# A change to a kernel

A Trainium2 kernel in raw Bass. Each change is traced through the code before it is run; then its result is given, and at the end why.

## The inputs

From the reference program:

~~~python
kernel_name = 'mk_sandwich_d1_jaxref_r4_2e3101'
~~~

The reference program's inputs, by name, type and shape:

~~~text
L0_attn_x: float32 [2, 1024, 1024]
L0_attn_Wq: float32 [1024, 1024]
L0_attn_Wk: float32 [256, 1024]
L0_attn_Wv: float32 [256, 1024]
L0_attn_Wo: float32 [1024, 1024]
L0_ffn_gate_Wq: int32 [2752, 512]
L0_ffn_up_Wq: int32 [2752, 512]
L0_ffn_down_Wq: int32 [1024, 1376]
L0_ffn_gate_scale: float32 [2752, 16]
L0_ffn_gate_zero: float32 [2752, 16]
L0_ffn_up_scale: float32 [2752, 16]
L0_ffn_up_zero: float32 [2752, 16]
L0_ffn_down_scale: float32 [1024, 43]
L0_ffn_down_zero: float32 [1024, 43]
~~~

## The kernel

This version passes the check below. Parts that the changes do not touch are left out, as marked.

~~~python
import numpy as np
import concourse.bass as bass
from concourse import mybir
from contextlib import ExitStack
F32 = mybir.dt.float32
F16 = mybir.dt.float16
BF16 = mybir.dt.bfloat16
I32 = mybir.dt.int32
ACT = mybir.ActivationFunctionType
ALU = mybir.AluOpType
AX = mybir.AxisListType
P = 128
BATCH, T, E = 2, 1024, 1024
TOK = BATCH * T
NT = TOK // P
NC = E // P
HEADS, KVH, DH = 32, 8, 32
GQ = HEADS // KVH
UT = T // P
QW = GQ * P
HALF = DH // 2
GW = 2 * P
NPAIR = HEADS // 8 + 1
TB = 512
NTB = TOK // TB
# ... lines 26 to 32 left out
MS = 2.0 ** 15
HS = 2.0 ** -45
SV, SK, SQ, SO, SG, SU, SD = 0, 1, 2, 6, 7, 8, 9
# ... lines 36 to 38 left out
def wait(eng, sem, value):
    if isinstance(value, int) and value <= 0:
        return
    eng.wait_ge(sem, value)
def apart(eng, sem):
    eng.sem_inc(sem, 1)
def loop(eng, first, last, body):
    body(first)
    if last - first > 1:
        with eng.Fori(first + 1, last) as r:
            body(r)
    body(last)
N_GROUPS, N_WO, N_EARLY = 6, 4, 3
FFN_AT, LOAD_Z_AT = (4, 9, 14), (3, 8, 13)
UNITS, BB, QB = 2 * KVH, 36, 6
HB = QB // 2
# ... lines 55 to 61 stand in the diff
    return l * (l + 1) // 2
def tile_of(s):
# ... lines 64 to 79 left out
def load_unit(sp, K, u):
    b, r = place_of(u)
    for row, hl in ((0, 0), (DH, 1), (2 * DH, 0)):
        src = K.q_dram[hl, r * P:(r + 1) * P, b * T:(b + 1) * T].rearrange("(h d) n -> d h n", h=GQ)
        sp.dma_start(K.qst[u % 3][row:row + DH, :, :], src).then_inc(K.ld_in[u % 3], 16)
    for row, hl in ((0, 0), (DH, 0), (2 * DH, 1)):
        sp.dma_start(K.kst[u % 3][row:row + DH, :], K.k_dram[hl, r * DH:(r + 1) * DH, b * T:(b + 1) * T])\
            .then_inc(K.ld_in[u % 3], 16)
def store_rows(sp, K, u):
    for hl in range(2):
        sp.dma_start(K.qst[u % 3][96 + hl:97 + hl, :, :], K.mrow[hl * 32:(hl + 1) * 32, :]).then_inc(K.rows_in, 16)
def multiply_for_max(nc, pe, K, bank, G):
    u, s = divmod(G, BB)
    l, kt = tile_of(s), key_tile(s)
    if s == 0:
        pe.wait_ge(K.ld_in[u % 3], (u // 3 + 1) * 96)
    wait(pe, K.m_red, G - M_RING + 1)
    diagonal = s == base(l)
    if diagonal:
        nc.tensor.matmul(bank, K.identb[:], K.maskb[:], start=True, stop=False, skip_group_check=True)
    for h in range(GQ):
        last = nc.tensor.matmul(bank[:, h * P:(h + 1) * P], K.qst[u % 3][0:96, h, l * P:(l + 1) * P],
                                K.kst[u % 3][0:96, kt * P:(kt + 1) * P],
                                start=not diagonal, stop=True, skip_group_check=True)
    last.then_inc(K.m_mm, 1)
def greatest_of_block(nc, dve, K, bank, G):
    u, s = divmod(G, BB)
    l = tile_of(s)
    dve.wait_ge(K.m_mm, G + 1)
    if s == 0:
        wait(dve, K.m_all, u)
    nc.vector.tensor_reduce(K.mpart[:, :, l, s - base(l)], bank.rearrange("p (h c) -> p h c", h=GQ), AX.X, ALU.max)\
        .then_inc(K.m_red, 1)
def greatest_of_unit(nc, dve, K, u):
    dve.wait_ge(K.m_red, (u + 1) * BB)
    nc.vector.tensor_reduce(K.negm[:], K.mpart[:].rearrange("p h t k -> p (h t) k"), AX.X, ALU.max, negate=True)\
        .then_inc(K.m_all, 1)
    dve.wait_ge(K.m_all, u + 1)
    wait(dve, K.rows_t, u)
    nc.vector.tensor_scalar(K.maug[:, 0, :], K.negm[:], 1.0 / MS, None, ALU.mult).then_inc(K.maug_hi, 1)
    dve.wait_ge(K.maug_hi, u + 1)
    nc.vector.scalar_tensor_tensor(K.maug[:, 1, :], K.negm[:], 1.0 / MS, K.maug[:, 0, :], ALU.mult, ALU.subtract)\
        .then_inc(K.maug_ok, 1)
def turn_rows(nc, K, bank):
    nc.tensor.transpose(bank.bitcast(F16)[0:2 * GQ * UT, 0:P], K.maug[:].rearrange("p x n -> p (x n)"), K.ident[:])\
# ... lines 125 to 130 stand in the diff
        ps = lambda n, s, d: ctx.enter_context(nc.psum_tensor("a_" + n, s, d))
        sem = lambda n: ctx.enter_context(nc.semaphore("a_" + n))
        whl = [K.weights[:, g, :, :, :] for g in range(N_GROUPS)]
# ... lines 134 to 149 stand in the diff
        tmp1 = sb("tmp1", [P, 8], F32)
        tmp2 = sb("tmp2", [P, 3], F32)
        st6 = sb("st6", [P, 2, 2, 6], F32)
        mv = sb("mv", [P, 2, 2], F32)
        ve = sb("ve", [P, 2], F32)
        sd = sb("sd", [P, 2], F32)
        rs = sb("rs", [P, 2], F32)
        XP = ps("xp", [P, NC, P], F32)
        VP = [ps(f"vp{i}", [P, TB], F32) for i in range(2)]
        PR = [[ps(f"pr{i}{h}", [P, TB], F32) for h in range(2)] for i in range(2)]
        x_in = [sem(f"x_in{i}") for i in range(3)]
        w_in = [sem(f"w_in{i}") for i in range(2)]
        tab_in, z_in = sem("tab_in"), sem("z_in")
        const_ok = sem("const_ok")
        stats, var_ok, std_ok, rstd_ok, xn_ok = (sem(n) for n in ("stats", "var_ok", "std_ok", "rstd_ok", "xn_ok"))
        tr_ok, hi_ok, lo_ok = sem("tr_ok"), sem("hi_ok"), sem("lo_ok")
        w_max, w_row, w_top, w_all = (sem(n) for n in ("w_max", "w_row", "w_top", "w_all"))
        chain, sc_ok = sem("chain"), sem("sc_ok")
# ... lines 168 to 185 stand in the diff
        def gathered(g):
            return PR[1][1] if g < N_EARLY else VP[0]
# ... lines 188 to 193 left out
        def _(sp):
            def load_x(n):
                wait(sp, tr_ok, n - 2)
                sp.dma_start(xin[:, n % 3, :], xv[n]).then_inc(x_in[n % 3], 16)
            def load_w(g):
                if 2 <= g < N_GROUPS + 2:
                    wait_group(sp, g - 2)
                elif g >= N_GROUPS + 2:
                    sp.wait_ge(w_max, g - 1)
                if g < N_GROUPS:
                    src = wqkv[g]
                else:
                    src = wo[:, (g - N_GROUPS) * NC * GW:(g - N_GROUPS + 1) * NC * GW]
                sp.dma_start(wraw[:, g % 2, :], src).then_inc(w_in[g % 2], 16)
# ... lines 208 to 222 stand in the diff
            load_w(1)
            load_x(2)
            load_x(3)
            sp.dma_start(tab[:], tables).then_inc(tab_in, 16)
# ... lines 227 to 230 left out
            for k, t, j in pairs():
                if k < 2:
                    load_w(k + 4)
                elif k < 6:
                    load_w(k + 4)
                n = next_tile(k)
                if n is not None and n + 2 < NT:
                    load_x(n + 2)
                if k == 10:
                    for i in range(2):
                        sp.wait_ge(r_out[i], 64 * ((STORED + 1 - i) // 2))
                    sp.wait_ge(w_max, N_GROUPS + N_WO)
# ... lines 243 to 256 stand in the diff
            nc.gpsimd.memset(K.ident[:], 0.0).then_inc(const_ok, 1)
            nc.gpsimd.memset(K.identb[:], 0.0).then_inc(const_ok, 1)
            nc.gpsimd.memset(K.maskb[:], 0.0).then_inc(const_ok, 1)
            pool.wait_ge(const_ok, 4)
            for m in (ident32, K.ident, K.identb):
                nc.gpsimd.affine_select(out=m[:], in_=m[:], compare_op=ALU.not_equal, fill=1.0, base=0,
                                        pattern=[[-1, P]], channel_multiplier=1).then_inc(const_ok, 1)
            nc.gpsimd.affine_select(out=K.maskb[:], in_=K.maskb[:], compare_op=ALU.is_ge, fill=MASKED, base=0,
                                    pattern=[[0, GQ], [-1, P]], channel_multiplier=1).then_inc(const_ok, 1)
            nc.gpsimd.memset(ones[:], 1.0).then_inc(const_ok, 1)
            pool.wait_ge(const_ok, 9)
            nc.gpsimd.memset(K.kst01[96:98, :, :], MS).then_inc(const_ok, 1)
            pool.wait_ge(const_ok, 10)
            nc.gpsimd.memset(K.mpart[:], MASKED).then_inc(const_ok, 1)
            def low(g):
                pool.wait_ge(w_scaled, g)
                nc.gpsimd.tensor_tensor(whl[g][:, 1, :, :], wraw[:, g % 2, :].rearrange("p (c n) -> p c n", c=NC),
                                        whl[g][:, 0, :, :], ALU.subtract).then_inc(lo_pool, 1)
# ... lines 275 to 289 stand in the diff
            def link(ins):
                links[0] += 1
                ins.then_inc(chain, 1)
                dve.wait_ge(chain, links[0])
            def statistics(n):
# ... lines 295 to 301 left out
                nc.vector.tensor_scalar(ve[:, k:k + 1], mv[:, k, 1:2], EPS, None, ALU.add).then_inc(var_ok, 1)
            def normalise(n):
                i, k = n % 3, n % 2
                dve.wait_ge(std_ok, n + 1)
                nc.vector.reciprocal(rs[:, k:k + 1], sd[:, k:k + 1]).then_inc(rstd_ok, 1)
                dve.wait_ge(rstd_ok, n + 1)
                nc.vector.tensor_scalar(xin[:, i, :], xin[:, i, :], mv[:, k, 0:1], rs[:, k:k + 1],
                                        ALU.subtract, ALU.mult).then_inc(xn_ok, 1)
            def low(n):
                dve.wait_ge(hi_ok, n + 1)
                nc.vector.tensor_tensor(K.xT[:, 1, :, n * P:(n + 1) * P], XP[:], K.xT[:, 0, :, n * P:(n + 1) * P],
                                        ALU.subtract).then_inc(lo_ok, 1)
# ... lines 314 to 326 left out
            def scales(a, b, g):
# ... lines 328 to 331 left out
                nc.vector.tensor_scalar(K.sc[:, a:b].bitcast(I32), ebits[:, a:b], -1.0, float(268 << 23),
                                        ALU.mult, ALU.add).then_inc(sc_ok, 1)
                link(nc.vector.tensor_scalar(K.inv[:, a:b].bitcast(I32), ebits[:, a:b], float(14 << 23), None,
                                             ALU.subtract))
            def weight_low(g):
                dve.wait_ge(w_hi, g + 1)
# ... lines 338 to 353 stand in the diff
                    .then_inc(z_step, 1)
                dve.wait_ge(z_step, 2 * m + 1)
                nc.vector.scalar_tensor_tensor(zab[:], zab[:], 15.0, zs[:, 0, :], ALU.add, ALU.mult)\
# ... lines 357 to 399 left out
            for k, t, j in pairs():
# ... lines 401 to 407 left out
                if k + 3 < N_GROUPS:
                    highest(k + 3)
                    scales(k + 3, k + 4, k + 3)
                if k == LAST_PAIR:
                    constants()
                if k == LAST_PAIR + 1 - NPAIR:
# ... lines 414 to 422 stand in the diff
                    ffn_bound(FFN_AT.index(k))
                if k == FFN_AT[2]:
                    dve.wait_ge(w_max, N_GROUPS + N_WO)
# ... lines 426 to 433 stand in the diff
                k = n % 2
                act.wait_ge(var_ok, n + 1)
                wait(act, rstd_ok, n - 1)
                nc.scalar.activation(sd[:, k:k + 1], ve[:, k:k + 1], ACT.Sqrt, scale=XS ** -2).then_inc(std_ok, 1)
            def high(n):
                act.wait_ge(tr_ok, n + 1)
                nc.scalar.activation(K.xT[:, 0, :, n * P:(n + 1) * P], XP[:], ACT.Copy).then_inc(hi_ok, 1)
            def weight_high(g):
                act.wait_ge(sc_ok, g + 1)
                raw = wraw[:, g % 2, :].rearrange("p (c n) -> p c n", c=NC)
                nc.scalar.activation(whl[g][:, 0, :, :], raw, ACT.Copy, scale=K.sc[:, g:g + 1]).then_inc(w_hi, 1)
                if g >= 1:
                    act.wait_ge(w_hi, g + 1)
                    nc.scalar.activation(raw, raw, ACT.Copy, scale=K.sc[:, g:g + 1]).then_inc(w_scaled, 1)
# ... lines 448 to 457 stand in the diff
            weight_high(0)
            deviation(2)
# ... lines 460 to 469 left out
            for k, t, j in pairs():
                n = next_tile(k)
                if n is not None:
# ... lines 473 to 487 stand in the diff
            def gather(g):
                if g < N_GROUPS:
# ... lines 490 to 492 left out
                wait(pe, sc_ok, g)
                if g >= N_EARLY:
                    pe.wait_ge(v_out, 4 if g < N_GROUPS else NT)
                src = own[:, g:g + 1] if g < N_GROUPS else own[:, SO:SD + 1]
                nc.tensor.transpose(gathered(g)[0:1 if g < N_GROUPS else 4, 0:P], src, ident32[:]).then_inc(w_row, 1)
# ... lines 498 to 505 left out
            def transposes(n):
# ... lines 507 to 510 left out
                last.then_inc(tr_ok, 1)
            def values(n):
# ... lines 513 to 516 left out
                for c in range(NC):
                    for a, b in ((0, 0), (0, 1), (1, 0)):
                        last = nc.tensor.matmul(VP[n % 2][:, 0:GW], K.xT[:, a, c, n * P:(n + 1) * P], whl[0][:, b, c, :],
                                                start=(c == 0 and a == b), stop=(c == NC - 1 and a == 1))
                last.then_inc(v_mm, 1)
            def project(k, t, j):
                if t == 0:
                    wait_group(pe, j + 1)
                if k == 1:
                    pe.wait_ge(sc_ok, N_EARLY)
# ... lines 527 to 538 stand in the diff
                                                    start=(c == 0 and a == b), stop=(c == NC - 1 and a == 1))
                last.then_inc(p_mm, 1)
            transposes(0)
# ... lines 542 to 554 left out
            for k, t, j in pairs():
# ... lines 556 to 558 left out
                elif k == 17:
                    gather(N_GROUPS)
                elif k == 18:
                    broadcast(N_GROUPS)
# ... lines 563 to 565 left out
                if k + 3 < N_GROUPS:
                    broadcast(k + 3)
# ... lines 568 to 584 stand in the diff
        cu = K.work[:, RING * QW:RING * QW + 2 * T].rearrange("p (b n) -> p b n", b=2)
        den = K.work[:, RING * QW + 2 * T:RING * QW + 3 * T]
        rden = K.work[:, RING * QW + 3 * T:RING * QW + 4 * T]
# ... lines 588 to 594 stand in the diff
        d_flat, d_inv, d_dram, d_in = sem("d_flat"), sem("d_inv"), sem("d_dram"), sem("d_in")
        norm_ok, c_hi, c_lo = sem("norm_ok"), sem("c_hi"), sem("c_lo")
        wo_hi, wo_lo = sem("wo_hi"), sem("wo_lo")
        l_inv, l_cu, l_hi, l_lo = sem("l_inv"), sem("l_cu"), sem("l_hi"), sem("l_lo")
        FINAL = UNITS - 1
        block = ctx.enter_context(nc.Block())
        LAST = NQUADS + 1
        def context_of(u, half):
# ... lines 603 to 613 left out
        def _(sp):
            def load(u):
                wait(sp, st_done, (u - 2) * BB)
                load_unit(sp, K, u)
            def rows(u):
                sp.wait_ge(rows_out, u + 1)
                wait(sp, st_done, (u - 2) * BB)
                store_rows(sp, K, u)
            def flatten(u):
                sp.wait_ge(den_ok, (u + 1) * 4)
                wait(sp, d_inv, u)
                for h in range(GQ):
                    sp.dma_start(den32[h * 32:(h + 1) * 32, :], den[h * DH:h * DH + 1, :]).then_inc(d_flat, 16)
            def spread(u):
                sp.wait_ge(d_inv, u + 1)
                sp.dma_start(K.den_dram[u].rearrange("(p n) -> p n", p=P), rden32[:]).then_inc(d_dram, 16)
                sp.wait_ge(d_dram, (u + 1) * 16)
                wait(sp, norm_ok, u)
# ... lines 632 to 640 stand in the diff
                    flatten(u - 1)
                    if u + 2 < UNITS:
                        load(u + 2)
                    spread(u - 1)
                if u + 1 < UNITS:
                    rows(u + 1)
# ... lines 647 to 653 stand in the diff
                    pe.wait_ge(rows_in, (u + 1) * 32)
                wait(pe, exp_done, G - ST_RING + 1)
                kt = key_tile(s)
                nc.tensor.matmul(ST[G % ST_RING][:], K.kst[u % 3][0:98, kt * P:(kt + 1) * P],
                                 K.qst[u % 3][0:98, :, l * P:(l + 1) * P], start=True, stop=True).then_inc(st_done, 1)
            def weigh(G, u, s):
                l = tile_of(s)
                bank = u * 4 + l // 2
                first, final = s == base(l) and l % 2 == 0, s == base(l + 1) - 1 and l % 2 == 1
# ... lines 663 to 668 stand in the diff
                    pe.wait_ge(l_cu, bank - 1 - FINAL * 4)
# ... lines 670 to 676 stand in the diff
                                                start=(first and x == 0), stop=(final and x == 1),
                                                skip_group_check=True)
                last.then_inc(av_done, 1)
            def rows(u, G):
                pe.wait_ge(maug_ok, u + 1)
                wait(pe, K.m_red, min(G, UNITS * BB))
                turn_rows(nc, K, M[G % M_RING])
            for g in range(LAST):
                st, m, av = blocks_of(g), blocks_of(g + MAX_LEAD), blocks_of(g - 1)
# ... lines 686 to 695 left out
                for i in range(HB, QB):
                    if st:
                        scores(*st[i])
                    if m:
                        if i == HB and maxed is not None:
                            pe.wait_ge(rows_out, maxed + 1)
                        multiply_for_max(nc, pe, K, M[m[i][0] % M_RING], m[i][0])
        @block.scalar
        def _(act):
            def exps(G, u, s):
                act.wait_ge(st_done, G + 1)
                wait(act, av_done, G - RING + 1)
                nc.scalar.activation(p32[:, G % RING, :], ST[G % ST_RING][:], ACT.Exp,
                                     scale=K.k_score[:, place_of(u)[1] // 2:place_of(u)[1] // 2 + 1]).then_inc(exp_done, 1)
            def rows(u, G):
                act.wait_ge(rows_t, u + 1)
                wait(act, rows_in, u * 32)
                copy_rows(nc, K, M[G % M_RING])
            def empty(u, a):
                bank = u * 4 + a
                act.wait_ge(av_done, u * BB + base(2 * a + 2))
                wait(act, norm_ok, u - 1)
                nc.scalar.activation(cu[:, u % 2, a * 2 * P:(a + 1) * 2 * P],
                                     AV[bank % 2][:, 0, :, :].rearrange("p t n -> p (t n)"), ACT.Copy).then_inc(cu_ok, 1)
                wait(act, d_flat, u * 64)
                nc.scalar.activation(den[:, a * 2 * P:(a + 1) * 2 * P],
                                     AV[bank % 2][:, 1, :, :].rearrange("p t n -> p (t n)"), ACT.Copy).then_inc(den_ok, 1)
            def high(u):
                act.wait_ge(norm_ok, u + 1)
                nc.scalar.activation(context_of(u, 0), by_tile(cu[:, u % 2, :]), ACT.Copy).then_inc(c_hi, 1)
            def last_high(a):
                act.wait_ge(l_cu, a + 1)
                nc.scalar.activation(context_of(FINAL, 0)[:, 2 * a:2 * a + 2, :],
                                     by_tile(cu[:, FINAL % 2, :])[:, 2 * a:2 * a + 2, :], ACT.Copy).then_inc(l_hi, 1)
            for g in range(LAST + 1):
# ... lines 731 to 736 left out
                        empty(u, a)
                if maxed is not None:
# ... lines 739 to 744 stand in the diff
                u, q = divmod(g - 4, NQ)
                if q == 0 and 0 < u < UNITS:
                    high(u - 1)
                c = wo_chunk(g)
                if c is not None:
                    act.wait_ge(wo_in, 16)
                    wait(act, wo_lo, c)
                    nc.scalar.activation(K.wohl[:, c, 0, :], K.wo_raw[:, c, :], ACT.Copy, scale=K.sc[:, SO:SO + 1])\
                        .then_inc(wo_hi, 1)
        @block.vector
        def _(dve):
# ... lines 756 to 759 left out
            def last_context(a):
                bank = FINAL * 4 + a
                dve.wait_ge(av_done, FINAL * BB + base(2 * a + 2))
# ... lines 763 to 765 left out
                nc.vector.reciprocal(inverse, AV[bank % 2][:, 1, :, :].rearrange("p t n -> p (t n)")).then_inc(l_inv, 1)
                dve.wait_ge(l_inv, a + 1)
                here = cu[:, FINAL % 2, a * 2 * P:(a + 1) * 2 * P]
                nc.vector.tensor_tensor(here, AV[bank % 2][:, 0, :, :].rearrange("p t n -> p (t n)"), inverse, ALU.mult)\
                    .then_inc(l_cu, 1)
                dve.wait_ge(l_hi, a + 1)
                nc.vector.tensor_tensor(context_of(FINAL, 1)[:, 2 * a:2 * a + 2, :], by_tile(here),
                                        context_of(FINAL, 0)[:, 2 * a:2 * a + 2, :], ALU.subtract).then_inc(l_lo, 1)
            for g in range(LAST + 1):
# ... lines 775 to 780 stand in the diff
                for u, a in bank_ended(g - 1):
                    if u == FINAL:
                        last_context(a)
                for b in m[HB:QB]:
                    greatest_of_block(nc, dve, K, M[b[0] % M_RING], b[0])
                u = unit_maxed(g)
                if u is not None:
                    greatest_of_unit(nc, dve, K, u)
                c = wo_chunk(g - 1)
                if c is not None:
                    dve.wait_ge(wo_hi, c + 1)
                    nc.vector.scalar_tensor_tensor(K.wohl[:, c, 1, :], K.wo_raw[:, c, :], K.sc[:, SO:SO + 1],
# ... lines 793 to 801 stand in the diff
                nc.gpsimd.affine_select(out=d, in_=d, compare_op=ALU.is_ge, fill=0.0, base=0,
                                        pattern=[[0, GQ], [1, P]], channel_multiplier=-1).then_inc(mask_done, 1)
            def normalise(u):
                pool.wait_ge(d_in, (u + 1) * 64)
                pool.wait_ge(cu_ok, (u + 1) * 4)
                nc.gpsimd.tensor_tensor(cu[:, u % 2, :], cu[:, u % 2, :], rden[:], ALU.mult).then_inc(norm_ok, 1)
            def low(u):
                pool.wait_ge(c_hi, u + 1)
                nc.gpsimd.tensor_tensor(context_of(u, 1), by_tile(cu[:, u % 2, :]), context_of(u, 0), ALU.subtract)\
                    .then_inc(c_lo, 1)
            for g in range(LAST + 1):
# ... lines 813 to 818 stand in the diff
                if q == 2 and 0 < u < UNITS:
                    low(u - 1)
N_SUM = 9
N_PROD, CHUNKS = 7, 2 * (GROUPS + 1)
FACTOR = (0, 2, 1, 3, 6, 5, 4)
BANK = (0, 1, 2, 0, 1, 3, 2)
OPENS = (0, 1, 2, 5)
ITEMS = (1, 3, 0, 2)
W_SUMS = ((0, 1, 3, ALU.add, 2), (2, 0, 3, ALU.add, 3), (4, 0, 2, ALU.add, 4), (5, 2, 3, ALU.subtract, 4),
# ... lines 828 to 832 left out
def phase_tail(nc, K, x, x1_dram, gu_q, gu_sz, down_q, down_sz, h_dram, out):
    with ExitStack() as ctx:
        sb = lambda n, s, d: ctx.enter_context(nc.sbuf_tensor("d_" + n, s, d))
        ps = lambda n, s, d: ctx.enter_context(nc.psum_tensor("d_" + n, s, d))
        sem = lambda n: ctx.enter_context(nc.semaphore("d_" + n))
# ... lines 838 to 846 left out
        sd = sb("sd", [P, 2], F32)
        rs = sb("rs", [P, 2], F32)
        nb = sb("nb", [P, 1], F32)
        const_ok = sem("const_ok")
# ... lines 851 to 853 left out
        stats, var_ok, std_ok, rs_ok = sem("stats"), sem("var_ok"), sem("std_ok"), sem("rs_ok")
# ... lines 855 to 892 left out
        PLACES = (((0, 7, chunks(wc0[:])), (7, 9, chunks(kb(x1_flat, 4, 8))), (9, 16, chunks(kb(held, 0, 14))),
# ... lines 894 to 912 left out
        PS = ps("ps", [P, 8, TB], F32)
        bank = lambda e, j: PS[:, e % 2 * 4 + BANK[j], :]
# ... lines 915 to 935 left out
        def _(sp):
            def load(i):
                wait(sp, x1_ok, i - 1)
                sp.dma_start(xin[:, i % 2, :], xv[tile_at(i)]).then_inc(x_in[i % 2], 16)
            def load_chunk(c):
# ... lines 941 to 952 left out
                for q in range(4):
                    src = gu_sz.rearrange("(j q) n -> q j n", q=4)[q, :, 2 * o:2 * o + 4 * n]
                    sp.dma_start(gsz_of(c)[q * 32:(q + 1) * 32, :, 0:4 * n], src.partition_broadcast(32)).then_inc(z_in[k], 16)
            def load_down(g):
# ... lines 957 to 968 left out
                for q in range(w // 32):
                    src = down_sz[g * 4 + q:g * 4 + q + 1].rearrange("a x n -> (a x) n")
                    sp.dma_start(dsz[k][q * 32:(q + 1) * 32, :, :], src.partition_broadcast(32)).then_inc(dz_in[k], 16)
            def store(e):
                c, b = divmod(e, 2)
                w = width(c)
                sp.wait_ge(lo1_ok, e + 1)
                sp.wait_ge(lo2_ok, e + 1)
                for half in range(2):
                    n = half * T + b * TB
                    sp.dma_start(h_dram[c, 0:w, :, n:n + TB], hh[e % 2][half][0:w, :, :]).then_inc(h_out[e % 2], 16)
            def load_h(tb, place, signal):
                first, last, space = PLACES[tb % 2][place]
                for a, b, n in ((first, min(last, 2 * GROUPS), P), (max(first, 2 * GROUPS), last, LASTW)):
                    for x in range(2 if a < b else 0):
                        src = h_dram[a:b, 0:n, x, tb * TB:(tb + 1) * TB].rearrange("c p n -> p c n")
# ... lines 985 to 1145 left out
        def split(c, j):
            w = width(c)
            if j in SUM_OF:
                q = SUM_OF[j]
                src, ready = wsum_of(c)[:, q % 2, 0:4 * w], (w_sum, 5 * c + q + 1)
            else:
                k = 0 if j == 1 else 3
                src, ready = wf_of(c)[:, k, 0:4 * w], (w_mul, 4 * c + ITEMS.index(k) + 1)
            src = src.rearrange("p (j i) -> p j i", j=4)
            return [wc[c % 2][:, j, x, :, 0:w] for x in range(2)], src, ready
        @block.scalar
        def _(act):
# ... lines 1158 to 1171 left out
            def copy_out(i):
# ... lines 1173 to 1176 left out
                dst = sums[:, B11:B21 + 1:B21 - B11, :] if i % 2 == 0 else sums[:, B12:B22 + 1:B22 - B12, :]
# ... lines 1178 to 1295 left out
        def _(dve):
# ... lines 1297 to 1312 left out
            def unpack(c, i):
                w, k = width(c), ITEMS[i]
                raw = gq_of(c)[:, :, k % 2 * w:(k % 2 + 1) * w]
                dst = nib_of(c)[:, i % 2, 0:4 * w].rearrange("p (j i) -> p j i", j=4)
# ... lines 1317 to 1332 left out
            def scaled(c, i):
                n, k = width(c), ITEMS[i]
                dst = wf_of(c)[:, k, 0:4 * n].rearrange("p (j i) -> p j i", j=4)
# ... lines 1336 to 1495 left out
            for e in range(1, N_E):
                c, b = divmod(e, 2)
                first = b == 0 and c + 1 < CHUNKS
# ... lines 1499 to 1628 left out
def build(nc, x, wqkv, wo, szs, gu_q, gu_sz, down_q, down_sz, tables, q_dram, k_dram, den_dram, x1_dram, h_dram, out):
    K = Shared()
    K.q_dram, K.k_dram, K.den_dram = q_dram, k_dram, den_dram
    with ExitStack() as ctx:
        sb = lambda n, s, d: ctx.enter_context(nc.sbuf_tensor(n, s, d))
        K.ident = sb("ident", [P, P], F16)
        K.identb = sb("identb", [P, P], BF16)
        K.sc = sb("sc", [P, 16], F32)
        K.inv = sb("inv", [P, 16], F32)
        K.k_score = sb("k_score", [P, 4], F32)
        K.sc_gu = sb("sc_gu", [P, 2], F32)
        K.k_att, K.k_y, K.k_gate, K.k_h = (sb(n, [P, 1], F32) for n in ("k_att", "k_y", "k_gate", "k_h"))
        region = sb("region", [P, REGION], F16)
        K.xT = region[:, 0:2 * NC * TOK].rearrange("p (x c n) -> p x c n", x=2, c=NC)
        K.weights = region[:, 2 * NC * TOK:].rearrange("p (g x c n) -> p g x c n", g=N_GROUPS, x=2, c=NC)
        K.work = region[:, 0:REGION - 2 * NC * TOK].bitcast(F32)
        K.ctxT = region[:, REGION - 2 * NC * TOK:].rearrange("p (n b x c q) -> p n b x c q", n=UT, b=BATCH, x=2, c=NC)
        K.X = region[:].rearrange("p (n m x c q) -> p n m x c q", n=UT, m=7, x=2, c=NC // 2)
        K.region = region
        held = sb("held", [P, N_SUM * TB], F32)
        wos = sb("wos", [P, NC + 1, 2 * E], F16)
        K.held, K.wos = held, wos
        K.vals = held[:, 0:NT * GW].rearrange("p (n c) -> p n c", n=NT)
        K.maskb = held[:, NT * GW:NT * GW + QW // 2].bitcast(BF16)
        K.sums = held[:].rearrange("p (s n) -> p s n", s=N_SUM)
        K.wohl = wos[:, 0:NC, :].rearrange("p c (x n) -> p c x n", x=2)
        K.wo_raw = wos[:, 1:NC + 1, :].bitcast(F32)
        with ExitStack() as heads:
            sb = lambda n, s, d: heads.enter_context(nc.sbuf_tensor(n, s, d))
            sem = lambda n: heads.enter_context(nc.semaphore(n))
            K.early = sb("early", [P, 2 * NC * GW + 3 * E], F32)
            kst01 = sb("kst01", [P, 2, T], F16)
            K.mpart = sb("mpart", [P, GQ, UT, UT], F32)
            K.negm = sb("negm", [P, GQ * UT], F32)
# ... lines 1663 to 1668 stand in the diff
            K.ld_in = [sem(f"ld_in{i}") for i in range(3)]
# ... lines 1670 to 1675 stand in the diff
def rope_tables():
    f = np.float32
    inv = (f(1.0) / np.power(f(500000.0), np.arange(0, DH, 2, dtype=f) / f(DH))).astype(f)
# ... lines 1679 to 1683 left out
    ang = (np.arange(T, dtype=f)[:, None] * scaled[None]).astype(f)
# ... lines 1685 to 1696 left out
def kernel(**inputs):
# ... lines 1698 to 1720 left out
    inner = lambda n, s, t: nc.dram_tensor(n, s, t, kind="Internal").ap()
    q_dram, k_dram = inner("q_rows", (2, E, TOK), F16), inner("k_rows", (2, KVH * DH, TOK), F16)
# ... lines 1723 to 1731 left out
~~~

## The check

Each version is built for the chip and then run in the instruction-level simulator with its race detector on. The run must end, and the outputs must be finite and agree with the reference within bounds. A version can fail by a data race, a semaphore race, a deadlock, NaN or inf, wrong values, a read of memory that it has not written, or a refusal by the build. The simulator fills memory that was never written with NaN and refuses most reads of bytes that still belong to an earlier tile.

## Change 1, to the kernel above

~~~diff
--- before.py
+++ after.py
@@ -55,7 +55,8 @@
 NQ = BB // QB
 NQUADS = UNITS * NQ
 MAX_LEAD = NQ + 2
-EARLY_BLOCKS, BESIDE_BLOCKS = MAX_LEAD * QB, BB
+EARLY_BLOCKS = MAX_LEAD * QB
+LAST_PAIR = NTB * NPAIR - 1
 STORED = 7
 RING, ST_RING, M_RING = 2 * QB, 3, 3
 def base(l):
@@ -125,6 +126,36 @@
         .then_inc(K.rows_t, 1)
 def copy_rows(nc, K, bank):
     nc.scalar.activation(K.mrow[:], bank.bitcast(F16)[0:2 * GQ * UT, 0:P], ACT.Copy).then_inc(K.rows_out, 1)
+def rotate(nc, dve, K, banks, k):
+    t0 = k // NPAIR % 2 * TB
+    dve.wait_ge(K.p_mm, k + 1)
+    wait(dve, K.r_lo, k - 1)
+    for out, half in ((K.ra, 0), (K.rb, 1)):
+        src = banks[half][:, None, :].broadcast_to([P, 2, TB])
+        nc.vector.tensor_tensor(out[:, k % 2, :, :], src, K.tab[:, :, t0:t0 + TB], ALU.mult).then_inc(K.r_mul, 1)
+def rotated_sums(nc, pool, K, k):
+    pool.wait_ge(K.r_mul, 2 * k + 2)
+    for half, op in ((0, ALU.subtract), (1, ALU.add)):
+        nc.gpsimd.tensor_tensor(K.ra[:, k % 2, half, :], K.ra[:, k % 2, half, :], K.rb[:, k % 2, 1 - half, :], op)\
+            .then_inc(K.r_add, 1)
+def rotated_high(nc, act, K, k):
+    act.wait_ge(K.r_add, 2 * k + 2)
+    wait(act, K.r_out[k % 2], 64 * (k // 2))
+    nc.scalar.activation(K.rhl[:, k % 2, :, 0, :], K.ra[:, k % 2, :, :], ACT.Copy).then_inc(K.r_hi, 1)
+def rotated_low(nc, pool, K, k):
+    pool.wait_ge(K.r_hi, k + 1)
+    nc.gpsimd.tensor_tensor(K.rhl[:, k % 2, :, 1, :], K.ra[:, k % 2, :, :], K.rhl[:, k % 2, :, 0, :], ALU.subtract)\
+        .then_inc(K.r_lo, 1)
+def store_pair(sp, K, k):
+    t, j = divmod(k, NPAIR)
+    sp.wait_ge(K.r_lo, k + 1)
+    dram = K.k_dram if j == 0 else K.q_dram
+    row = 0 if j == 0 else (j - 1) * GW
+    for half in range(2):
+        for hl in range(2):
+            dst = dram[hl, row:row + GW, t * TB:(t + 1) * TB]
+            dst = dst.rearrange("(h x d) n -> h x d n", x=2, d=HALF)[:, half, :, :]
+            sp.dma_start(dst, K.rhl[:, k % 2, half, hl, :]).then_inc(K.r_out[k % 2], 16)
 def phase_project(nc, K, x, wqkv, wo, szs, tables):
     with ExitStack() as ctx:
         sb = lambda n, s, d: ctx.enter_context(nc.sbuf_tensor("a_" + n, s, d))
@@ -134,16 +165,16 @@
         wraw = K.early[:, 0:2 * NC * GW].rearrange("p (i n) -> p i n", i=2)
         xin = K.early[:, 2 * NC * GW:].rearrange("p (i n) -> p i n", i=3)
         spare = K.wos[:].rearrange("p c n -> p (c n)").bitcast(F32)
-        tab = spare[:, 0:2 * T].rearrange("p (x n) -> p x n", x=2)
-        ra, rb = (spare[:, 2 * T + i * 4 * TB:2 * T + (i + 1) * 4 * TB].rearrange("p (k x n) -> p k x n", k=2, x=2)
+        tab = K.tab = spare[:, 0:2 * T].rearrange("p (x n) -> p x n", x=2)
+        K.ra, K.rb = (spare[:, 2 * T + i * 4 * TB:2 * T + (i + 1) * 4 * TB].rearrange("p (k x n) -> p k x n", k=2, x=2)
                   for i in range(2))
-        rhl = spare[:, 2 * T + 8 * TB:2 * T + 12 * TB].bitcast(F16).rearrange("p (k h x n) -> p k h x n", k=2, h=2, x=2)
+        K.rhl = spare[:, 2 * T + 8 * TB:2 * T + 12 * TB].bitcast(F16).rearrange("p (k h x n) -> p k h x n", k=2, h=2, x=2)
         ident32 = sb("ident32", [P, P], F32)
         zs = spare[:, 2 * T + 12 * TB:2 * T + 12 * TB + 688].rearrange("p (i n) -> p i n", i=2)
         zab = sb("zab", [P, 344], F32)
         wpart = sb("wpart", [P, N_WO], F32)
         own = sb("own", [P, 16], F32)
-        ones = sb("ones", [P, P], F32)
+        ones = K.ones
         top = sb("top", [P, 16], F32)
         spread4 = sb("spread4", [P, 4], F32)
         ebits = sb("ebits", [P, 16], I32)
@@ -168,18 +199,16 @@
         w_hi, w_scaled, lo_dve, lo_pool = sem("w_hi"), sem("w_scaled"), sem("lo_dve"), sem("lo_pool")
         z_step, z_used, rest_max = sem("z_step"), sem("z_used"), sem("rest_max")
         v_mm, v_out = sem("v_mm"), sem("v_out")
-        p_mm, r_mul, r_add, r_hi, r_lo = (sem(n) for n in ("p_mm", "r_mul", "r_add", "r_hi", "r_lo"))
-        r_out = K.r_out
+        p_mm, r_mul, r_out = K.p_mm, K.r_mul, K.r_out
         MB = [XP[:, 4 * i:4 * i + 4, :].rearrange("p c q -> p (c q)") for i in range(2)] + [VP[1][:]]
         xv = x.rearrange("(n p) e -> n p e", p=P)
         block = ctx.enter_context(nc.Block())
         def pairs():
             return [(k, k // NPAIR, k % NPAIR) for k in range(NTB * NPAIR)]
-        LAST_PAIR = NTB * NPAIR - 1
         def beside(k):
-            n = BESIDE_BLOCKS // NPAIR + 1
+            n = EARLY_BLOCKS // NPAIR + 1
             first = (k - (LAST_PAIR + 1 - NPAIR)) * n
-            return range(first, min(first + n, BESIDE_BLOCKS)) if first >= 0 else range(0)
+            return range(first, min(first + n, EARLY_BLOCKS)) if first >= 0 else range(0)
         def next_tile(k):
             t, j = divmod(k, NPAIR)
             return 4 * (t + 1) + j if t + 1 < NTB and j < 4 else None
@@ -208,15 +237,6 @@
             def load_z(i):
                 wait(sp, z_used, i // 2)
                 sp.dma_start(zs[:, i % 2, :], szs[i]).then_inc(z_in, 16)
-            def store(k, t, j):
-                sp.wait_ge(r_lo, k + 1)
-                dram = K.k_dram if j == 0 else K.q_dram
-                row = 0 if j == 0 else (j - 1) * GW
-                for half in range(2):
-                    for hl in range(2):
-                        dst = dram[hl, row:row + GW, t * TB:(t + 1) * TB]
-                        dst = dst.rearrange("(h x d) n -> h x d n", x=2, d=HALF)[:, half, :, :]
-                        sp.dma_start(dst, rhl[:, k % 2, half, hl, :]).then_inc(r_out[k % 2], 16)
             load_x(0)
             load_w(0)
             load_x(1)
@@ -243,14 +263,14 @@
                     sp.wait_ge(lo_pool, N_GROUPS - 1)
                     load_unit(sp, K, 0)
                     load_unit(sp, K, 1)
-                if k == LAST_PAIR:
-                    sp.wait_ge(K.rows_out, 1)
-                    store_rows(sp, K, 0)
-                store(k, t, j)
+                if k < LAST_PAIR:
+                    store_pair(sp, K, k)
                 if k in LOAD_Z_AT:
                     m = LOAD_Z_AT.index(k)
                     load_z(2 * m)
                     load_z(2 * m + 1)
+            sp.wait_ge(K.rows_out, 1)
+            store_rows(sp, K, 0)
         @block.gpsimd
         def _(pool):
             nc.gpsimd.memset(ident32[:], 0.0).then_inc(const_ok, 1)
@@ -275,15 +295,16 @@
             low(1)
             low(2)
             for k, t, j in pairs():
-                pool.wait_ge(r_mul, 2 * k + 2)
-                for half, op in ((0, ALU.subtract), (1, ALU.add)):
-                    nc.gpsimd.tensor_tensor(ra[:, k % 2, half, :], ra[:, k % 2, half, :], rb[:, k % 2, 1 - half, :], op)\
-                        .then_inc(r_add, 1)
+                if k < LAST_PAIR:
+                    rotated_sums(nc, pool, K, k)
                 if k + 3 < N_GROUPS:
                     low(k + 3)
-                pool.wait_ge(r_hi, k + 1)
-                nc.gpsimd.tensor_tensor(rhl[:, k % 2, :, 1, :], ra[:, k % 2, :, :], rhl[:, k % 2, :, 0, :],
-                                        ALU.subtract).then_inc(r_lo, 1)
+                if k < LAST_PAIR:
+                    rotated_low(nc, pool, K, k)
+                if k == LAST_PAIR:
+                    pool.wait_ge(tr_ok, NT - 1)
+                    pool.wait_ge(K.r_lo, LAST_PAIR)
+                    nc.gpsimd.memset(K.kst[2][96:98, :], MS).then_inc(const_ok, 1)
         @block.vector
         def _(dve):
             links = [0]
@@ -338,16 +359,6 @@
                 nc.vector.scalar_tensor_tensor(whl[g][:, 1, :, :], wraw[:, g % 2, :].rearrange("p (c n) -> p c n", c=NC),
                                                K.sc[:, g:g + 1], whl[g][:, 0, :, :], ALU.mult, ALU.subtract)\
                     .then_inc(lo_dve, 1)
-            def rotate(k, t):
-                if k == 0:
-                    dve.wait_ge(tab_in, 16)
-                dve.wait_ge(p_mm, k + 1)
-                wait(dve, r_lo, k - 1)
-                t0 = t % 2 * TB
-                for out, half in ((ra, 0), (rb, 1)):
-                    src = PR[k % 2][half][:, None, :].broadcast_to([P, 2, TB])
-                    nc.vector.tensor_tensor(out[:, k % 2, :, :], src, tab[:, :, t0:t0 + TB], ALU.mult)\
-                        .then_inc(r_mul, 1)
             def ffn_bound(m):
                 dve.wait_ge(z_in, 32 * (m + 1))
                 nc.vector.scalar_tensor_tensor(zab[:], zs[:, 1, :], -1.0, zs[:, 1, :], ALU.mult, ALU.max)\
@@ -414,9 +425,12 @@
                     dve.wait_ge(const_ok, 11)
                 for G in beside(k):
                     greatest_of_block(nc, dve, K, MB[G % M_RING], G)
-                if k == LAST_PAIR:
-                    greatest_of_unit(nc, dve, K, 0)
-                rotate(k, t)
+                    if G == BB - 1:
+                        greatest_of_unit(nc, dve, K, 0)
+                if k == 0:
+                    dve.wait_ge(tab_in, 16)
+                if k < LAST_PAIR:
+                    rotate(nc, dve, K, PR[k % 2], k)
                 if n is not None:
                     low(n)
                 if k in FFN_AT:
@@ -426,8 +440,6 @@
                     nc.vector.tensor_reduce(own[:, SO:SO + 1], wpart[:], AX.X, ALU.max).then_inc(rest_max, 1)
                 if k == 17:
                     highest(N_GROUPS)
-            for G in range(BESIDE_BLOCKS, EARLY_BLOCKS):
-                greatest_of_block(nc, dve, K, MB[G % M_RING], G)
         @block.scalar
         def _(act):
             def deviation(n):
@@ -448,10 +460,6 @@
             def values(n):
                 act.wait_ge(v_mm, n + 1)
                 nc.scalar.activation(K.vals[:, n, :], VP[n % 2][:, 0:GW], ACT.Copy, scale=QS).then_inc(v_out, 1)
-            def rotated_high(k):
-                act.wait_ge(r_add, 2 * k + 2)
-                wait(act, r_out[k % 2], 64 * (k // 2))
-                nc.scalar.activation(rhl[:, k % 2, :, 0, :], ra[:, k % 2, :, :], ACT.Copy).then_inc(r_hi, 1)
             deviation(0)
             deviation(1)
             high(0)
@@ -473,15 +481,17 @@
                     deviation(n)
                 if k + 3 < N_GROUPS:
                     weight_high(k + 3)
-                if k == LAST_PAIR:
-                    act.wait_ge(K.rows_t, 1)
-                    copy_rows(nc, K, VP[0][:])
-                rotated_high(k)
+                if k < LAST_PAIR:
+                    rotated_high(nc, act, K, k)
                 if n is not None:
                     high(n)
                 if j == 4 and t + 1 < NTB:
                     for n in range(4 * t + 4, 4 * t + 8):
                         values(n)
+            act.wait_ge(K.rows_t, 1)
+            copy_rows(nc, K, VP[0][:])
+            act.wait_ge(rstd_ok, NT)
+            nc.scalar.activation(sd[:, 0:1], sd[:, 0:1], ACT.Exp).then_inc(std_ok, 1)
         @block.tensor
         def _(pe):
             pe.wait_ge(const_ok, 9)
@@ -527,12 +537,17 @@
                 pe.wait_ge(lo_ok, 4 * t + 4)
                 wait(pe, r_mul, 2 * k - 2)
                 blocks = list(beside(k))
+                places = [16 * i // len(blocks) for i in range(1, len(blocks))] + [15] if blocks else []
                 if k == LAST_PAIR + 1 - NPAIR:
                     pe.wait_ge(v_out, NT)
                 for half in range(2):
                     for c in range(NC):
-                        if (half * NC + c) % 2 == 1 and blocks:
+                        if half * NC + c in places:
                             multiply_for_max(nc, pe, K, MB[blocks[0] % M_RING], blocks.pop(0))
+                        if k == LAST_PAIR and (half, c) == (1, 4):
+                            pe.wait_ge(K.maug_ok, 1)
+                            pe.wait_ge(sc_ok, N_GROUPS + 1)
+                            turn_rows(nc, K, VP[0][:])
                         for a, b in ((0, 0), (0, 1), (1, 0)):
                             last = nc.tensor.matmul(PR[k % 2][half][:], whl[j + 1][:, a, c, half * P:(half + 1) * P],
                                                     K.xT[:, b, c, t * TB:(t + 1) * TB],
@@ -568,17 +583,12 @@
                 if j == 4 and t + 1 < NTB:
                     for n in range(4 * t + 4, 4 * t + 8):
                         values(n)
-            pe.wait_ge(K.maug_ok, 1)
-            pe.wait_ge(sc_ok, N_GROUPS + 1)
-            turn_rows(nc, K, VP[0][:])
-            for G in range(BESIDE_BLOCKS, EARLY_BLOCKS):
-                multiply_for_max(nc, pe, K, MB[G % M_RING], G)
 def phase_attention(nc, K, wo):
     with ExitStack() as ctx:
         sb = lambda n, s, d: ctx.enter_context(nc.sbuf_tensor("b_" + n, s, d))
         ps = lambda n, s, d: ctx.enter_context(nc.psum_tensor("b_" + n, s, d))
         sem = lambda n: ctx.enter_context(nc.semaphore("b_" + n))
-        ones = sb("ones", [P, DH], F32)
+        ones = K.ones[:, 0:DH]
         den32 = sb("den32", [P, 32], F32)
         rden32 = sb("rden32", [P, 32], F32)
         p32 = K.work[:, 0:RING * QW].rearrange("p (r n) -> p r n", r=RING)
@@ -588,7 +598,8 @@
         ST = [ps(f"st{i}", [P, QW], F32) for i in range(ST_RING)]
         M = [ps(f"m{i}", [P, QW], F32)[:] for i in range(M_RING)]
         AV = [ps(f"av{i}", [P, 2, 2, P], F32) for i in range(2)]
-        const_ok, wo_in = sem("const_ok"), sem("wo_in")
+        last_pair = [av[:].rearrange("p x t n -> p (x t n)") for av in AV]
+        wo_in = sem("wo_in")
         m_all, maug_ok, rows_t, rows_out, rows_in, mpart = K.m_all, K.maug_ok, K.rows_t, K.rows_out, K.rows_in, K.mpart
         st_done, exp_done, mask_done, av_done = (sem(n) for n in ("st_done", "exp_done", "mask_done", "av_done"))
         cu_ok, den_ok = sem("cu_ok"), sem("den_ok")
@@ -632,9 +643,10 @@
                 for h in range(GQ):
                     src = K.den_dram[u:u + 1, h * T:(h + 1) * T]
                     sp.dma_start(rden[h * DH:(h + 1) * DH, :], src.partition_broadcast(DH)).then_inc(d_in, 16)
+            load(2)
+            store_pair(sp, K, LAST_PAIR)
             for i in range(2):
                 sp.wait_ge(K.r_out[i], 64 * NTB * NPAIR // 2)
-            load(2)
             sp.dma_start(K.wo_raw, wo.rearrange("p (c n) -> p c n", c=NC)).then_inc(wo_in, 16)
             for u in range(UNITS):
                 if u > 0:
@@ -647,7 +659,6 @@
             sp.wait_ge(wo_in, 16)
         @block.tensor
         def _(pe):
-            pe.wait_ge(const_ok, 2)
             def scores(G, u, s):
                 l = tile_of(s)
                 if s == 0:
@@ -663,6 +674,8 @@
                 pe.wait_ge(exp_done, G + 1)
                 if s == base(l):
                     pe.wait_ge(mask_done, u * UT + l + 1)
+                if first and bank < 2:
+                    pe.wait_ge(K.r_mul, 2 * LAST_PAIR + 2)
                 if first and bank - 2 < FINAL * 4:
                     wait(pe, den_ok, bank - 1)
                 elif first:
@@ -670,7 +683,7 @@
                 b, r = place_of(u)
                 kt = b * UT + key_tile(s)
                 v = K.vals[:, kt, r * DH:(r + 1) * DH]
-                for x, lhs in ((0, v), (1, ones[:])):
+                for x, lhs in ((0, v), (1, ones)):
                     for h in range(GQ):
                         last = nc.tensor.matmul(AV[bank % 2][h * DH:(h + 1) * DH, x, l % 2, :], lhs,
                                                 p32[:, G % RING, h * P:(h + 1) * P],
@@ -739,6 +752,8 @@
                     rows(maxed, min((g + MAX_LEAD) * QB + HB, UNITS * BB))
                 for b in st[HB:QB]:
                     exps(*b)
+                if g == 1:
+                    rotated_high(nc, act, K, LAST_PAIR)
                 for u, a in bank_ended(g - 1):
                     if u == FINAL:
                         last_high(a)
@@ -775,6 +790,8 @@
                 m = blocks_of(g + MAX_LEAD)
                 for b in m[0:HB]:
                     greatest_of_block(nc, dve, K, M[b[0] % M_RING], b[0])
+                if g == 0:
+                    rotate(nc, dve, K, last_pair, LAST_PAIR)
                 u, q = divmod(g - 2, NQ)
                 if q == 0 and 0 < u < UNITS:
                     invert(u - 1)
@@ -793,9 +810,6 @@
                                                    K.wohl[:, c, 0, :], ALU.mult, ALU.subtract).then_inc(wo_lo, 1)
         @block.gpsimd
         def _(pool):
-            nc.gpsimd.memset(ones[:], 1.0).then_inc(const_ok, 1)
-            pool.wait_ge(const_ok, 1)
-            nc.gpsimd.memset(K.kst[2][96:98, :], MS).then_inc(const_ok, 1)
             def mask(G, u, s):
                 pool.wait_ge(exp_done, G + 1)
                 d = p32[:, G % RING, :].rearrange("p (h q) -> p h q", h=GQ)
@@ -813,6 +827,10 @@
                 for G, u, s in blocks_of(g):
                     if s == base(tile_of(s)):
                         mask(G, u, s)
+                if g == 0:
+                    rotated_sums(nc, pool, K, LAST_PAIR)
+                elif g == 1:
+                    rotated_low(nc, pool, K, LAST_PAIR)
                 u, q = divmod(g - 3, NQ)
                 if q == 0 and 0 < u < UNITS:
                     normalise(u - 1)
@@ -1663,6 +1681,7 @@
             K.maug = sb("maug", [P, 2, GQ * UT], F16)
             K.mrow = sb("mrow", [2 * GQ * UT, P], F16)
             K.kst01 = kst01
+            K.ones = sb("ones", [P, P], F32)
             units = K.early[:].bitcast(F16)
             K.qst = [units[:, i * GQ * T:(i + 1) * GQ * T].rearrange("p (h n) -> p h n", h=GQ) for i in range(3)]
             K.kst = [kst01[:, 0, :], kst01[:, 1, :], units[:, 3 * GQ * T:3 * GQ * T + T]]
@@ -1670,6 +1689,7 @@
             K.m_mm, K.m_red, K.m_all, K.maug_hi, K.maug_ok = (sem(n) for n in ("m_mm", "m_red", "m_all", "maug_hi", "maug_ok"))
             K.rows_t, K.rows_out, K.rows_in = sem("rows_t"), sem("rows_out"), sem("rows_in")
             K.r_out = [sem("r_out0"), sem("r_out1")]
+            K.p_mm, K.r_mul, K.r_add, K.r_hi, K.r_lo = (sem(n) for n in ("p_mm", "r_mul", "r_add", "r_hi", "r_lo"))
             phase_project(nc, K, x, wqkv, wo, szs, tables)
             phase_attention(nc, K, wo)
         phase_tail(nc, K, x, x1_dram, gu_q, gu_sz, down_q, down_sz, h_dram, out)
~~~

### Trace

1. Hunks in order.
- Constants: `EARLY_BLOCKS = MAX_LEAD * QB`, global `LAST_PAIR`, `BESIDE_BLOCKS` gone.
- Shared helpers `rotate`, `rotated_sums`, `rotated_high`, `rotated_low`, `store_pair` over K.ra, K.rb, K.rhl, K.tab.
- Phase A: these become K names, ones becomes K.ones, and p_mm, r_mul, r_add, r_hi, r_lo move to K. `beside` spans EARLY_BLOCKS.
- Phase A SP: no store of pair 19; `store_rows` after the loop.
- Phase A Pool: no pair 19; memset of `K.kst[2][96:98]`.
- Phase A DVE: unit maximum after G 35; no rotate of 19.
- Phase A ACT: `copy_rows` after the loop, then an Exp on sd[:, 0:1].
- Phase A PE: new `places`; `turn_rows` inside project 19.
- Phase B: `last_pair` views of AV, const_ok gone, SP reordered, r_mul wait in weigh, pair 19 rotated at g 0 and 1.
- Build: K.ones and five semaphores.

2. Constants. BB=36 and QB=6 give NQ=6, MAX_LEAD=8, EARLY_BLOCKS=48. NTB=4 and NPAIR=5 give LAST_PAIR=19. `beside` has n = 48//5+1 = 10: k=15 takes G 0..9, k=16 10..19, k=17 20..29, k=18 30..39, k=19 40..47. Phase B starts with `blocks_of(g + MAX_LEAD)` at G 48, so the removed tail loops are covered.

3. PE placement. Ten blocks give places 1,3,4,6,8,9,11,12,14,15. Eight give 2,4,6,8,10,12,14,15. All are distinct, so every block is popped. With no blocks the conditional yields [] before any division.

4. Does DVE keep up with PE in A? At k=18 DVE reduces G 30..35, then `greatest_of_unit` waits m_red 36, which is its own count, and signals m_all and maug_ok. G 36 then waits m_all 1. On PE, G 36 waits `ld_in[1]` 96: six DMAs of 16, issued at k=10. PE's `m_red, G - 2` is met by DVE, whose only earlier need is p_mm of the previous pair. No cycle.

5. `turn_rows` in project 19 at (1,4), index 12. G 40..45 are already issued. It waits maug_ok 1 (DVE at k=18) and sc_ok 7. The call of scales for group 6 stands in left-out lines; the printed order has `highest(N_GROUPS)` at DVE k=17, `broadcast(N_GROUPS)` at PE k=18, and `constants()` at DVE k=19 before its blocks. The printed lines show nothing that puts those scales behind the end of project 19. The values in VP[0] were emptied by `v_out, NT` at k=15, and group 6's gather and broadcast, which `gathered` puts there too, are read by DVE before it raises `sc_ok` to 7. The transpose writes VP[0]'s bank, not the open PR accumulation, and the Trainium skill's PSUM page makes first_mm clear only its own bank. No partial sum is lost.

6. MB banks at k=15: XP is free by `lo_ok, 4*t+4` = 16, VP[1] by v_out 16. M_RING waits separate the engines afterwards.

7. Pool memset of kst[2]. In f32 units of K.early, wraw is 0..4095 and xin[i] starts at 4096+1024i. kst[2] starts at f16 12288 = f32 6144, the first half of xin[2]. That slot holds tiles 2,5,8,11,14. `tr_ok, NT - 1` = 15 means tile 14 has been transposed. Tile 15 sits in xin[0]. The bytes are free.
Is const_ok's twelfth increment ambiguous for a wait of 11? Pool first waits r_lo 19, which needs `rotate` 18 on DVE, after DVE's wait for 11 at k=15. PE's wait for 9 is at its very start. Ordered.

8. ACT Exp. sd[:, 0] was last written by deviation(14) and read by the reciprocal of tile 14. `rstd_ok, NT` = 16 follows both. The seventeenth std_ok increment comes after DVE's wait for 16, since rstd_ok 16 follows that wait. The result is never used. XS is not printed, so the size of the exponent cannot be formed exactly; sd is the deviation divided by XS. A positive power of two for fp16 splitting would keep it small. That stays a small residue.

9. SP in A. After the loop it waits rows_out 1; ACT supplies it after rows_t 1. Nothing in A waits for rows_in. Phase B's scores wait rows_in 32 for unit 0, already issued.

10. PSUM across phases. Phase A: XP banks 0-1, VP 2-3, PR 4,5,6,7. Phase B: ST 0-2, M 3-5, AV 6-7. Pair 19 wrote PR[1], banks 6 and 7, half 0 and half 1. `last_pair` names AV[0] and AV[1], 2*2*128 = 512 f32 each. Match. Could a PE write clobber them first? AV is written only by weigh. Its first groups are bank 0 (l=0) and bank 1 (l=2), both with `first and bank < 2` waiting r_mul 40, after both DVE reads. DVE touches only banks 6 and 7 there while PE uses ST and M, so no collision.

11. Pair 19 in B. DVE at g=0 reduces G 48..50, whose matmuls PE issues at g=0, then waits p_mm 20 and r_lo 18. r_mul reaches 40. Pool at g=0 masks blocks 0,1,3, then sums; r_add reaches 40. ACT at g=1 runs its exps to G 11 (av_done need 0, RING 12), then `rotated_high`: r_add 40 and r_out[1] 64*9 = 576, the nine odd stores 1..17, all issued in A. Store 19 waits r_lo 20, so it cannot fill that count. Pool at g=1 masks 6 and 10; the needed exps precede `rotated_high` on ACT. Then r_lo reaches 20. weigh at g=1 needs exp_done, masks and r_mul only. No cycle.
Operands: one PSUM input and one SBUF input on DVE; SBUF only on Pool. Legal. t0 = 19//5%2*512 = 512, as before.

12. SP in B. `load(2)` now precedes the r_out waits. place_of is left out, but units 0 and 1 load at k=10 with seven stored pairs, so both are batch 0, rows of j=1. If unit 2 continues as batch 0, r=2, it needs pairs 0,5 and 2,7. ACT's `rotated_high(9)` waited r_out[1] 256, and `rotated_high(8)` waited r_out[0] 256, so these stores landed. The last pair writes tb 3, rows 768..1023, disjoint. The wo load overwrites spare f32 1024..9215, which covers tab, ra, rb and rhl; it waits r_out 640 on both, and store 19 follows every reader. SP's `rows(1)` comes after, and needs nothing that PE must have before g=1.

13. Removed const_ok in B. PE read ones and kst[2] rows 96:98 behind it. K.ones was awaited by PE in A at const_ok 9. The kst[2] memset lies in phase A's block, while unit 2's scores begin at G 72. Pool raises `mask_done` in phase B only after that memset, and PE's `weigh` waits for `mask_done` from g=1 on, before G 72, so the memset is ordered before those scores. `load(2)` writes rows 0..95 only and `store_rows` writes qst only, so the MS rows survive.

14. Space. A's total is unchanged; B grows by 384 bytes. Heads total about 205.5 kB, plus about 2.4 kB in A, under about 212,800.

15. Weighing: no fault closes. The riskiest new access is DVE's read of pair 19 through AV in B, closed by `pe.wait_ge(K.r_mul, 2 * LAST_PAIR + 2)` and the matching bank numbers. Residual doubt lies in the left-out scales call, place_of and XS. The forecast is a pass.

Verdict before the run: it passes the check (chance of passing: 86 in 100).

### Result

The version read memory that it had not written, or went out of bounds.

~~~text
RuntimeError: Attempt to read data for psum tensor b_av0 (id: 14) accessed memory that's potentially conflicting with
  - a_pr10 (line 162, 
~~~

## Trying a fix

The message, cut inside its list of conflicts, says that a read through `b_av0` touches bytes that the simulator still holds as those of `a_pr10`; its 162 is that tensor's source line. `a_pr10` is `PR[1][0]`, where project 19 leaves half 0. Phase A's stack closes, phase B allocates `AV`, and at g 0 `rotate(nc, dve, K, last_pair, LAST_PAIR)` reads `last_pair[0]`, a view of AV[0], before any `weigh` has written it. Steps 10 and 11 matched banks and waits, but equal addresses do not make a new tensor the old one. The change's `last_pair` line set this off; half 1, from `a_pr11` to AV[1], has the same slip. The repair must give both phases one pair of tensors. `build` can own them beside `K.ones`; copying the pair out in phase A would undo the deferral.

~~~diff
--- before.py
+++ after.py
@@ -188,5 +188,5 @@
         XP = ps("xp", [P, NC, P], F32)
         VP = [ps(f"vp{i}", [P, TB], F32) for i in range(2)]
-        PR = [[ps(f"pr{i}{h}", [P, TB], F32) for h in range(2)] for i in range(2)]
+        PR = [[ps(f"pr0{h}", [P, TB], F32) for h in range(2)], K.last_pair]
         x_in = [sem(f"x_in{i}") for i in range(3)]
         w_in = [sem(f"w_in{i}") for i in range(2)]
@@ -598,6 +598,6 @@
         ST = [ps(f"st{i}", [P, QW], F32) for i in range(ST_RING)]
         M = [ps(f"m{i}", [P, QW], F32)[:] for i in range(M_RING)]
-        AV = [ps(f"av{i}", [P, 2, 2, P], F32) for i in range(2)]
-        last_pair = [av[:].rearrange("p x t n -> p (x t n)") for av in AV]
+        last_pair = K.last_pair
+        AV = [pr[:].rearrange("p (x t n) -> p x t n", x=2, t=2) for pr in last_pair]
         wo_in = sem("wo_in")
         m_all, maug_ok, rows_t, rows_out, rows_in, mpart = K.m_all, K.maug_ok, K.rows_t, K.rows_out, K.rows_in, K.mpart
@@ -1683,4 +1683,5 @@
             K.kst01 = kst01
             K.ones = sb("ones", [P, P], F32)
+            K.last_pair = [heads.enter_context(nc.psum_tensor(f"last_pair{h}", [P, TB], F32)) for h in range(2)]
             units = K.early[:].bitcast(F16)
             K.qst = [units[:, i * GQ * T:(i + 1) * GQ * T].rearrange("p (h n) -> p h n", h=GQ) for i in range(3)]
~~~

Both phases now name the same two tensors, so pair 19 is read through the tensor that project 19 wrote, and `weigh` still waits `r_mul` 40 before overwriting it. The bank total stays eight: 2 shared plus 2+2+2 in phase A, 2 shared plus 3+3 in phase B, and both shared banks are released before `PS`. `AV` becomes a list of access patterns, which printed uses accept. Left-out uses and faults behind the first read remain the risk. Chance of passing: 85 in 100.

The patched version passed the check.

The pass confirms that giving `PR[1]` and `AV` one pair of tensors ends the refused read, and that no second fault showed behind it; the patched version was not run on a chip. The patch ends the ownership fault and adds no wait: instructions and their order stay, only the banks move. The program therefore computes as before, and what the patch quiets is the check's objection to the read. It gives up no overlap and no part of the change, though two PSUM banks are now held through both phases. Half 1's share was not tested alone.

## Why change 1 failed

The deciding rule is that most reads through a new tensor of bytes that still belong to an earlier tensor are refused; it comes from the stated check and the message. Before the change, `rotate` read pair 19 in phase A through the tensors that project 19 had written, and `weigh` was the first to touch `AV`, so no read crossed from one allocation to another. With one allocation for writer and reader, the result also no longer depends on where two allocations place their banks.

On a chip, banks counted in allocation order put `pr10` and `pr11` at 6 and 7, as `av0` and `av1`; the message confirms the overlap for `av0`. `p_mm` orders the read after the matmuls, so the same values would likely be read. Only the checker objects; not run on a chip.

The trace in hindsight. Step 10 went wrong. It computed banks 6 and 7 for both pairs of tensors and closed with "Match.", as if equal addresses sufficed. The check's own text refuses most reads of bytes still belonging to an earlier tile, and asking who writes AV under that name before g = 0 finds nobody. Step 15 then named this very read as the riskiest and closed it with the `K.r_mul` wait and the matching bank numbers. The wait orders later AV writes but gives the first read no writer, and the bank numbers say nothing of which tensor owns the bytes.

Step 8 rightly left the size of `XS` as a residue, since its value is not printed. Step 5 rightly left the scales call for group 6 open: the printed `if k + 3 < N_GROUPS:` limits that line's calls to groups below 6, so the wait for `sc_ok` 7 rests on left-out lines. The patched version's pass shows that neither doubt hid a failure in this check. Step 4 says too much when it gives `p_mm` of the previous pair as DVE's only earlier need: `rotate` also waits `K.r_lo` for `k - 1`, and DVE waits `const_ok` 11 before its first block; the pass shows no deadlock from them. One smaller slip stands in step 12: the wo load begins at f32 1024 of `spare`, so it covers only the upper half of `tab`, which occupies 0..2047; the conclusion drawn there is not affected.

To carry over. When a change moves a read across a phase boundary, check that the reader's tensor is the same allocation that the writer used, not merely the same bank or bytes; in this check most reads of old data through a new tensor that has not yet written those bytes are refused even when ordering and addresses agree.
